# A change to a kernel

A Trainium2 kernel in raw Bass. Each change is traced through the code before it is run; then its result is given, and at the end why.

## The inputs

From the reference program:

~~~python
kernel_name = 'mk_adaln_attn_ffn_d2_seqx_r8_8de148'
~~~

The reference program's inputs, by name, type and shape:

~~~text
x: float32 [16, 128, 128]
cond_1024: float32 [16, 128]
L0_attn_key: float32 [256, 2, 128]
L0_attn_value: float32 [256, 2, 128]
L0_attn_in_proj_weight: float32 [384, 128]
L0_attn_out_weight: float32 [128, 128]
L0_cond2_weight_matrix: float32 [256, 128]
L0_cond2_W_proj: float32 [128, 128]
L0_cond2_b_proj: float32 [128]
L0_ffn_W_fc: float32 [512, 128]
L0_ffn_b_fc: float32 [512]
L0_ffn_A_fc: float32 [16, 128]
L0_ffn_B_fc: float32 [512, 16]
L0_ffn_W_proj: float32 [128, 512]
L0_ffn_b_proj: float32 [128]
L0_ffn_A_proj: float32 [16, 512]
L0_ffn_B_proj: float32 [128, 16]
L1_cond_Wx: float32 [128, 128]
L1_cond_Wh: float32 [128, 128]
L1_cond_b: float32 [128]
L1_attn_w_a: float32 [128, 128]
L1_attn_w_x: float32 [128, 128]
L1_attn_w_out: float32 [128, 64]
L1_attn_mat_v_real: float32 [64, 64]
L1_attn_mat_v_imag: float32 [64, 64]
L1_attn_last_hidden_real: float32 [64]
L1_attn_last_hidden_imag: float32 [64]
L1_cond2_Wxz: float32 [128, 128]
L1_cond2_bxz: float32 [128]
L1_cond2_Whz: float32 [128, 128]
L1_cond2_bhz: float32 [128]
L1_cond2_Wxr: float32 [128, 128]
L1_cond2_bxr: float32 [128]
L1_cond2_Whr: float32 [128, 128]
L1_cond2_bhr: float32 [128]
L1_cond2_Wxh: float32 [128, 128]
L1_cond2_bxh: float32 [128]
L1_cond2_Whh: float32 [128, 128]
L1_cond2_bhh: float32 [128]
L1_cond2_Whq: float32 [128, 128]
L1_cond2_bhq: float32 [128]
L1_ffn_Win: float32 [128, 64]
L1_ffn_bin_: float32 [64]
L1_ffn_W1: float32 [64, 16]
L1_ffn_b1: float32 [64, 16]
L1_ffn_W2: float32 [64, 16]
L1_ffn_b2: float32 [64]
L1_ffn_Wout: float32 [64, 128]
L1_ffn_bout: float32 [128]
~~~

## The kernel

This version passes the check below. Parts that the changes do not touch are left out, as marked.

~~~python
from contextlib import ExitStack
import numpy as np
import concourse.bass as bass
import concourse.mybir as mybir
F32 = mybir.dt.float32
F16 = mybir.dt.float16
BF16 = mybir.dt.bfloat16
I32 = mybir.dt.int32
ACT = mybir.ActivationFunctionType
ALU = mybir.AluOpType
AX = mybir.AxisListType
B, T, D = 16, 128, 128
TOK = B * T
NH, HD = 16, 8
F = 512
FB = F // 128
R = 16
NI = 64
NK = 8
CT = 8
CH = CT * B
NCH = T // CT
TILE = 512
NT = TOK // TILE
HB = B // 2
NEWTON_FIRST = 2
NEWTON_PER_CHUNK = 2
NEWTON_SCALED = 20
NEWTONS = 28
NEWTON_SCALE = 1.9
GROUPS = ((0, 128), (128, 384), (512, 512), (1024, 512), (1536, 512))
GROUP_AT = {0: 2, 3: 3, 6: 4}
RSQRT_MAGIC = float(0x5f3759df)
RSQRT_STEPS = 3
QMAX = 127.0
ROUND = 12582912.0
def bc(ap, axis, n):
    v = ap.unsqueeze(axis)
    return v.to_broadcast(list(v.shape[:axis]) + [n] + list(v.shape[axis + 1:]))
def build(nc, d, out):
    with ExitStack() as ctx:
        def sb(name, shape, dt=F32):
            return ctx.enter_context(nc.sbuf_tensor(name, shape, dt))
        def sem(name):
            return ctx.enter_context(nc.semaphore(name))
        psum = ctx.enter_context(nc.psum_tensor("psum", [128, 8, 512], F32))
        bank = [psum[:, i, :] for i in range(8)]
# ... lines 48 to 77 left out
        w2 = sb("w2", [128, NK])
        b2 = sb("b2", [128, 1])
        w_y = sb("w_y", [128, 128])
# ... lines 81 to 127 left out
        r_hi = sb("r_hi", [128, B], F16)
        r_lo = sb("r_lo", [128, B], F16)
        h_rnn = sb("h_rnn", [128, 2, CT, B])
# ... lines 131 to 142 left out
        xc = sb("xc", [128, 2, 3, CT + 1, HB])
# ... lines 144 to 148 left out
        s_all = sb("s_all", [128, 3, CT, B])
# ... lines 150 to 155 left out
        add = sb("add", [128, B, 2])
# ... lines 157 to 164 left out
        relu = sb("relu", [128, NK, 2 * CH])
        g_t = sb("g_t", [128, 2 * CH])
        g_s = sb("g_s", [128, 2 * CH])
# ... lines 168 to 184 left out
        (split_w, split_b, split_c, r_mm, r_h16, r_h, r_low) = (
            sem(n) for n in ("split_w", "split_b", "split_c", "r_mm", "r_h16", "r_h", "r_low"))
# ... lines 187 to 190 left out
        (g_rmm, g_zmm, g_cmm, g_rs, g_zs, g_oz, g_hs, g_rh16, g_rh, g_rlo, g_zhs, g_h16, g_h, g_hlo) = (
            sem(n) for n in ("g_rmm", "g_zmm", "g_cmm", "g_rs", "g_zs", "g_oz", "g_hs", "g_rh16", "g_rh", "g_rlo",
                             "g_zhs", "g_h16", "g_h", "g_hlo"))
        (y_pe, y_cp, i_mm, i_cp, q_re, q_mm, q_x, o_mm, g_mul, g_acc, stored) = (sem(n) for n in (
            "y_pe", "y_cp", "i_mm", "i_cp", "q_re", "q_mm", "q_x", "o_mm", "g_mul", "g_acc", "stored"))
        block = ctx.enter_context(nc.Block())
        @block.sync
        def _(sp):
            def load_x(g):
                first, n = GROUPS[g]
                at = slice(first, first + n)
                sp.dma_start(x_all[:, at], d["x"][:, at]).then_inc(ld_x[g], 16)
            load_x(0)
            for dst, src in ((w_qkv[:, :, :], "w_qkv"), (kmask[:, :], "kmask"), (w_o[:, :], "w_o")):
                sp.dma_start(dst, d[src]).then_inc(ld_att, 16)
            load_x(1)
            load_x(2)
            sp.dma_start(w_ff[:, :, :], d["w_ff"]).then_inc(ld_w, 16)
            load_x(3)
            load_x(4)
            for dst, src in ((c2_w[:, :, :], "c2_w"), (c2_b[:, :], "c2_b")):
                sp.dma_start(dst, d[src]).then_inc(ld_u, 16)
            for dst, src in ((a_ff[:, :], "a_ff"), (b_ff[:, :], "b_ff"), (bias_ff[:, :], "bias_ff")):
                sp.dma_start(dst, d[src]).then_inc(ld_ff, 16)
            sp.dma_start(w_rec[:, :, :], d["w_rec"]).then_inc(ld_rec, 16)
            for dst, src in ((w_rnn[:, :], "w_rnn"), (w_ax[:, :, :], "w_ax"),
                             (w_out2[:, :], "w_out2"), (v_ri[:, :, :], "v_ri"), (h0_ri[:, :], "h0_ri"),
                             (w_gx[:, :, :], "w_gx"), (b_gx[:, :, :], "b_gx"), (b_rnn[:, :], "b_rnn"), (w_q[:, :], "w_q"),
                             (b_q[:, :], "b_q"), (w_in[:, :], "w_in"), (b_in[:, :], "b_in"), (w1[:, :], "w1"),
                             (b1[:, :], "b1"), (w2[:, :], "w2"), (b2[:, :], "b2"), (w_y[:, :], "w_y"),
                             (b_y[:, :], "b_y")):
                sp.dma_start(dst, d[src]).then_inc(ld_l1, 16)
            with sp.Fori(0, NCH // 2) as p:
                sp.wait_ge(q_x, 2 * p + 2)
                sp.dma_start(out[:, bass.ds(p * 2 * CH, 2 * CH)],
                             x_all[:, bass.ds(p * 2 * CH, 2 * CH)]).then_inc(stored, 16)
            sp.wait_ge(stored, 16 * (NCH // 2))
        W_LOADS, U_LOADS, ATT_LOADS, FF_LOADS, V_LOADS, L1_LOADS = 16 * 1, 16 * 2, 16 * 4, 16 * 3, 16 * 2, 16 * 18
        INNER_AT = ((5, 6, 7), (0, 1, 2, 3, 4))
        @block.gpsimd
        def _(pool):
            pool.memset(ones[:, :], 1.0).then_inc(zeros_set, 1)
            pool.memset(q_par[:, :, :, :], 0.0).then_inc(zeros_set, 1)
            pool.memset(pt_par[:, :, :, :], 0.0).then_inc(zeros_set, 1)
            pool.memset(vinv_r[:, :], 0.0).then_inc(zeros_set, 1)
            pool.memset(vinv_i[:, :], 0.0).then_inc(zeros_set, 1)
            pool.memset(s_all[:, :, :, :], 0.0).then_inc(zeros_set, 1)
            pool.memset(keep[:, :, :], 0.0).then_inc(zeros_set, 1)
            def split_recurrent():
                pool.wait_ge(ld_rec, 16)
                pool.tensor_copy(w_hi[:, :, :], w_rec[:, :, :]).then_inc(split_w, 1)
                pool.wait_ge(split_w, 1)
                pool.tensor_tensor(w_lo[:, :, :], w_rec[:, :, :], w_hi[:, :, :], ALU.subtract).then_inc(split_w, 1)
                pool.wait_ge(split_w, 2)
            def split_biases():
# ... lines 246 to 248 left out
                pool.wait_ge(split_b, 2)
                pool.tensor_tensor(b_r1[:, :, :], b_gx[:, :, :], b_s[:, 0, :, :], ALU.subtract).then_inc(split_b, 1)
                pool.wait_ge(split_b, 3)
                pool.tensor_copy(b_s[:, 1, :, :], b_r1[:, :, :]).then_inc(split_b, 1)
                pool.wait_ge(split_b, 4)
                pool.tensor_tensor(b_s[:, 2, :, :], b_r1[:, :, :], b_s[:, 1, :, :], ALU.subtract).then_inc(split_b, 1)
                pool.wait_ge(split_b, 5)
            def k_heads(c, par):
# ... lines 257 to 280 left out
            run_attention(pool, attention)
            def scan_start(c2):
                pool.wait_ge(u_cp, c2 + 1)
                if isinstance(c2, int) and c2 == 0:
                    pool.tensor_copy(s_w[:, :, :], u_first[:, :, :]).then_inc(s_init, 1)
                else:
                    pool.wait_ge(s_s, 2 * c2)
                    pool.tensor_tensor(s_w[:, :, :], s_hist[:, CT - 1, :, :], u_first[:, :, :],
                                       ALU.add).then_inc(s_init, 1)
                pool.wait_ge(s_init, c2 + 1)
            def scan_step(c2, i):
                at = slice(HB * i, HB * i + HB)
                pool.tensor_tensor(m3[:, at, :, 0:2], a4[:, at, :].rearrange("p b (c k) -> p b c k", c=2),
                                   bc(s_w[:, :, :], 2, 2), ALU.mult).then_inc(s_m, 1)
                pool.wait_ge(s_m, CT * c2 + i + 1)
                pool.tensor_tensor(s_hist[:, i, :, :], m3[:, at, :, 0], m3[:, at, :, 1], ALU.add).then_inc(s_red, 1)
                if i < CT - 1:
                    pool.wait_ge(s_red, CT * c2 + i + 1)
                    pool.tensor_tensor(s_w[:, :, :], s_hist[:, i, :, :], m3[:, at, :, 2], ALU.add).then_inc(s_next, 1)
                    pool.wait_ge(s_next, (CT - 1) * c2 + i + 1)
            def scan_factors(c1):
                pool.wait_ge(a_cp, c1 + 1)
                pool.wait_ge(a_inv, 2 * c1 + 2)
                pool.wait_ge(a_root, c1 + 1)
                pool.tensor_tensor(fac_a[:, :], root[:, 0, :], inv_a[:, :], ALU.mult).then_inc(a_fac, 1)
                pool.wait_ge(a_fac, c1 + 1)
                pool.tensor_tensor(a4[:, :, 0:4:3], bc(ax[:, 0, 0, :], 2, 2), bc(fac_a[:, :], 2, 2),
                                   ALU.mult).then_inc(a_a4, 1)
                pool.tensor_tensor(a4[:, :, 2], ax[:, 0, 1, :], fac_a[:, :], ALU.mult).then_inc(a_a4, 1)
                pool.wait_ge(a_neg, c1 + 1)
                pool.tensor_tensor(a4[:, :, 1], ax_neg[:, :], fac_a[:, :], ALU.mult).then_inc(a_a4, 1)
                pool.wait_ge(a_a4, 3 * c1 + 3)
            def inner_sum(pair, kks):
                for kk in kks:
                    pool.wait_ge(q_re, NK * pair + kk + 1)
                    pool.tensor_tensor(g_t[:, :], relu[:, kk, :], bc(w2[:, kk], 1, 2 * CH),
                                       ALU.mult).then_inc(g_mul, 1)
                    pool.wait_ge(g_mul, NK * pair + kk + 1)
                    old = bc(b2[:, 0], 1, 2 * CH) if kk == 0 else g_s[:, :]
                    pool.tensor_tensor(g_s[:, :], g_t[:, :], old, ALU.add).then_inc(g_acc, 1)
                    pool.wait_ge(g_acc, NK * pair + kk + 1)
            def tick(k, par, rnn, front, scan, gru, y_, ffn, pair):
                c1, c2 = k - 1, k - 2
                if scan:
                    scan_start(c2)
                    for i in range(CT):
                        scan_step(c2, i)
                if ffn:
                    inner_sum(pair, INNER_AT[par])
                if front:
                    scan_factors(c1)
            run_ticks(pool, tick)
        ZEROS = 7
        def cond_psum(g):
            return bank[5 if g >= 2 else g][:, 0:GROUPS[g][1]]
        def fc_psum(t, k):
            return bank[2 + k] if t == 0 else bank[2 + k % 2]
        def proj_psum(t):
            return bank[6] if t < NT - 1 else bank[7]
        RELU_AT = ({0: (6,), 1: (7,)}, {4: (0,), 5: (1, 2), 6: (3, 4), 7: (5,)})
        def gate(w, par):
            return bank[2 * par + w % 2][:, CH * (w // 2):CH * (w // 2) + CH]
        @block.tensor
        def _(pe):
            pe.wait_ge(zeros_set, 1)
            def cond_sum(g):
                first, n = GROUPS[g]
                pe.wait_ge(c_prod, g + 1)
                pe.matmul(cond_psum(g), ones[:, :], prod[:, first:first + n], start=True, stop=True).then_inc(c_sum, 1)
# ... lines 350 to 368 left out
            def low_rank():
                pe.wait_ge(ld_ff, FF_LOADS)
                pe.wait_ge(s_psub, NCH)
                pe.matmul(bank[2][:, :], a_ff[:, 0:128], b_ff[:, 0:F], start=True, stop=True).then_inc(w_lora, 1)
                for k in range(FB):
# ... lines 374 to 406 left out
            def attn_o(b):
                pe.wait_ge(s_attc, b + 1)
                pe.matmul(bank[6][:, 256:384], w_o[:, :], attn_t[:, :], start=True, stop=True).then_inc(s_o, 1)
# ... lines 410 to 510 left out
            def ff_step(t, j):
                if j == 0:
                    ff_logits(t)
                if 1 <= j <= FB:
                    ff_fc(t, j - 1)
                if j > FB:
                    ff_proj(t, j - FB - 1)
                if j == CT - 1:
                    ff_proj(t, FB - 1)
# ... lines 520 to 524 left out
            def out_weights():
                pe.wait_ge(n_ev, NEWTONS)
                for k in range(2):
                    mm = pe.matmul(bank[7][:, 128 * k:128 * k + 128], v_ri[:, k, :], w_out2[0:64, :],
                                   start=True, stop=True)
                mm.then_inc(o_mm, 1)
# ... lines 531 to 533 left out
            pe.wait_ge(split_c, 2)
            def bias(ps, w, first):
                for part in range(3):
                    pe.matmul(ps, b_s[:, part, w, :], ones_b[:, :], start=(first and part == 0), stop=False,
                              skip_group_check=True)
            def rnn_in(k, par):
                pe.matmul(bank[5][:, CH * par:CH * par + CH], w_rnn[:, :], x_all[:, bass.ds(k * CH, CH)],
                          start=True, stop=False, skip_group_check=True)
            def gate_x(w, par, c):
                pe.matmul(gate(w, par), w_gx[:, w, :], x_all[:, bass.ds(c * CH, CH)], start=False,
                          stop=False, skip_group_check=True)
# ... lines 545 to 547 left out
                pe.matmul(ps, w_hi[:, w, :], hi, start=False, stop=False, skip_group_check=True)
                lo_ready()
                pe.matmul(ps, w_lo[:, w, :], lo, start=False, stop=False, skip_group_check=True)
                pe.matmul(ps, w_hi[:, w, :], lo, start=False, stop=True, skip_group_check=True).then_inc(done, 1)
            def nothing():
                pass
            def scan_ax(par, parts):
                for i in parts:
                    w, h = i // 2, i % 2
                    mm = pe.matmul(bank[4][64 * h:64 * h + 64, NI * w:NI * w + NI], w_ax[:, w, :],
                                   h_rnn[:, par, :, HB * h:HB * h + HB], start=True, stop=True)
                    if i == 7:
                        mm.then_inc(a_mm, 1)
            def scan_y(parts):
                for w in parts:
                    mm = pe.matmul(bank[6][:, 0:CH], g_out[:, w, :], s_all[:, w, :, :], start=(w == 2), stop=(w == 1))
                if 1 in parts:
                    mm.then_inc(y_mm, 1)
            def tick(k, par, rnn, front, scan, gru, y_, ffn, pair):
                c1, c2, c3, c4 = k - 1, k - 2, k - 3, k - 4
                odd = 1 - par
                for j in range(CT):
                    if gru:
# ... lines 571 to 574 left out
                        four(gate(0, odd)[:, cols], 1, hi, lo,
                             nothing if start else lambda: pe.wait_ge(g_h16, n),
                             nothing if start else lambda: pe.wait_ge(g_hlo, n), g_rmm)
                        four(gate(1, odd)[:, cols], 2, hi, lo, nothing, nothing, g_zmm)
                    if rnn:
# ... lines 580 to 582 left out
                        four(bank[5][:, CH * par + B * j:CH * par + B * j + B], 0, hi[:, :], lo[:, :],
                             nothing if start else lambda: pe.wait_ge(r_h16, m),
                             nothing if start else lambda: pe.wait_ge(r_low, m), r_mm)
                    if isinstance(k, int) and k < NT - 1:
                        ff_step(k + 1, j)
# ... lines 588 to 592 left out
                    if front and j == 1:
                        scan_ax(odd, range(6, 8))
                    if y_ and j == 2:
                        pe.wait_ge(g_h, CT * c4 + CT)
                        pe.matmul(bank[6][:, CH * par:CH * par + CH], w_q[:, :], hg[:, par, :, :, 1],
                                  start=True, stop=True).then_inc(y_pe, 1)
                    if scan and j == 4:
                        pe.wait_ge(x_cp, 2 * c2 + 2)
                        if isinstance(c2, int) and c2 == 0:
                            pe.wait_ge(v_out, 6)
                        scan_y((2,))
                    if scan and j == 6:
                        pe.wait_ge(x_1, c2 + 1)
                        gate_x(0, par, c2)
                    if front and j == 7:
                        pe.wait_ge(a_xc, c1 + 1)
                        pe.wait_ge(a_roll, c1 + 1)
                        if isinstance(c1, int) and c1 == 0:
                            pe.wait_ge(v_inv, 4)
                        pe.matmul(bank[4][:, 256:384], vinv_r[:, :], xc[:, odd, 1:3, 0:CT, :],
                                  start=True, stop=False)
                    if gru:
                        four(gate(2, odd)[:, cols], 3, rh_hi[:, :], rh_lo[:, :],
                             lambda: pe.wait_ge(g_rh16, n + 1), lambda: pe.wait_ge(g_rlo, n + 1), g_cmm)
                    if front and j == 0:
                        scan_ax(odd, range(2, 6))
                    if scan and j == 1:
                        bias(gate(0, par), 0, True)
                    if scan and j == 2:
                        bias(gate(1, par), 1, True)
                        bias(gate(2, par), 2, False)
                    if scan and j == 4:
                        pe.wait_ge(s_s, 2 * c2 + 2)
                        scan_y((0, 1))
                    if scan and j == 6:
                        gate_x(1, par, c2)
                        gate_x(2, par, c2)
                    if ffn and par == 1 and j == 3:
                        pe.wait_ge(y_cp, c4 + 1)
                        if not (isinstance(pair, int) and pair == 0):
                            pe.wait_ge(q_x, 2 * pair)
                        pe.matmul(bank[7][:, 256:512], w_in[:, :], y_g[:, :], start=True, stop=True).then_inc(i_mm, 1)
                    if ffn and par == 0 and j == 5:
                        pe.wait_ge(g_acc, NK * pair + NK)
                        pe.matmul(bank[7][:, 256:512], w_y[:, :], g_s[:, :], start=True, stop=True).then_inc(q_mm, 1)
                    if front and j == 7:
                        pe.wait_ge(a_xn, c1 + 1)
                        pe.matmul(bank[4][:, 256:384], vinv_i[:, :], xc[:, odd, 0:2, 0:CT, :],
                                  start=False, stop=True).then_inc(u_mm, 1)
                    if j == 7 and rnn is True and not (isinstance(k, int) and k == NCH - 1):
                        pe.wait_ge(r_h16, CT * k + CT)
                        rnn_in(k + 1, odd)
                    if isinstance(k, int) and k == 1 and j == CT - 1:
                        out_weights()
            pe.wait_ge(f_x, 1)
            rnn_in(0, 0)
            run_ticks(pe, tick)
        @block.scalar
        def _(act):
# ... lines 652 to 657 left out
            def element_gelu():
                act.wait_ge(ld_u, U_LOADS)
                act.wait_ge(u_1, 1)
                act.activation(u_c2[:, :], bank[7][:, 0:B], ACT.Gelu, bias=c2_b[:, 0:1]).then_inc(u_g, 1)
            def cond_exp(g):
                first, n = GROUPS[g]
                act.wait_ge(c_sub, g + 1)
                act.activation(wts[:, first:first + n], prod[:, first:first + n], ACT.Exp,
                               scale=float(D) ** -0.5).then_inc(c_exp, 1)
            def newton_ev(n):
                if n >= NEWTONS:
                    return
                act.wait_ge(n_x, n + 1)
                act.activation(xx[:, :, :], bank[7][:, 128:384], ACT.Copy).then_inc(n_ev, 1)
            def q_parts(c, par):
                for o in range(2):
                    src = bank[4][:, 0:CH].rearrange("p (g o s) -> p g o s", g=4, o=2)[:, :, o, :]
                    dst = q_par[:, par, o, :].rearrange("p (g o s) -> p g o s", g=4, o=2)[:, :, o, :]
                    act.activation(dst, src, ACT.Copy).then_inc(s_qpar, 1)
            def kv_parts(c, par):
                if not (isinstance(c, int) and c < 2):
                    act.wait_ge(s_vtb, c - 1)
                act.wait_ge(s_qkv, c + 1)
                act.activation(kv[:, par, :, :], bank[4][:, 128:384], ACT.Copy).then_inc(s_kv, 1)
# ... lines 682 to 716 left out
            def ff_gelu(t, k):
# ... lines 718 to 720 left out
                act.activation(g_ff[:, t % 2, k, :], fc_psum(t, k)[:, :], ACT.Gelu,
                               bias=bias_ff[:, k:k + 1]).then_inc(f_ge, 1)
            for k in range(FB):
                ff_gelu(0, k)
            def ff_step(t, j):
                if 2 <= j < 2 + FB:
                    ff_gelu(t, j - 2)
            act.wait_ge(ld_l1, L1_LOADS)
            act.wait_ge(h0_set, 2)
            def square_step(c1, i):
                act.wait_ge(a_y, (RSQRT_STEPS + 1) * c1 + i + 1)
                act.activation(rsq_t[:, :, :], rsq[:, :, :], ACT.Square).then_inc(a_yy, 1)
            def tick(k, par, rnn, front, scan, gru, y_, ffn, pair):
                c1, c2, c3, c4 = k - 1, k - 2, k - 3, k - 4
                odd = 1 - par
                for j in range(CT):
# ... lines 737 to 739 left out
                    if gru:
                        n = CT * c3 + j
                        act.wait_ge(g_rmm, n + 1)
                        act.activation(g_r[:, :], gate(0, odd)[:, cols], ACT.Sigmoid).then_inc(g_rs, 1)
                        act.wait_ge(g_zmm, n + 1)
                        act.activation(g_z[:, :], gate(1, odd)[:, cols], ACT.Sigmoid).then_inc(g_zs, 1)
                        act.activation(keep[:, :, 1], gate(1, odd)[:, cols], ACT.Sigmoid,
                                       scale=-1.0).then_inc(g_oz, 1)
                    if rnn:
                        m = CT * k + j
                        act.wait_ge(r_mm, m + 1)
                        ps = bank[5][:, CH * par + B * j:CH * par + B * j + B]
                        act.activation(h_rnn[:, par, j, :], ps, ACT.Tanh, bias=b_rnn[:, 0:1]).then_inc(r_h, 1)
                        act.activation(r_hi[:, :], ps, ACT.Tanh, bias=b_rnn[:, 0:1]).then_inc(r_h16, 1)
                    if front and j in (3, 4, 5):
                        square_step(c1, j - 3)
                    if front and j == 7:
                        act.wait_ge(a_xc, c1 + 1)
                        act.activation(xc[:, odd, 0, 1:CT + 1, :], xc[:, odd, 2, 1:CT + 1, :], ACT.Copy,
                                       scale=-1.0).then_inc(a_xn, 1)
                    if gru:
                        act.wait_ge(g_cmm, n + 1)
                        act.activation(add[:, :, 0], gate(2, odd)[:, cols], ACT.Tanh).then_inc(g_hs, 1)
                    if front and j == 6:
                        roll = xc[:, odd, :, 0, :]
                        if isinstance(c1, int) and c1 == 0:
                            act.activation(roll, h0_3[:, :].unsqueeze(2).to_broadcast([128, 3, HB]),
                                           ACT.Copy).then_inc(a_roll, 1)
                        else:
                            act.activation(roll, xc[:, par, :, CT, :], ACT.Copy).then_inc(a_roll, 1)
                    if scan and j in (0, 3):
                        h = j // 3
                        rows = slice(64 * h, 64 * h + 64)
                        act.activation(s_all[rows, 2, :, HB * h:HB * h + HB], xc[rows, par, 1, 1:CT + 1, :],
                                       ACT.Copy).then_inc(x_cp, 1)
                    if scan and j == 3:
                        act.wait_ge(s_red, CT * c2 + CT)
                        for h in range(2):
                            rows = slice(64 * h, 64 * h + 64)
                            act.activation(s_all[rows, 0:2, :, HB * h:HB * h + HB],
                                           s_hist[rows, :, :, :].rearrange("p t b c -> p c t b"),
                                           ACT.Copy).then_inc(s_s, 1)
                    if front and j == 1:
                        act.wait_ge(a_mm, c1 + 1)
                        act.activation(ax2[:, :, :, :], bank[4][:, 0:256], ACT.Square).then_inc(a_sq, 1)
                    if front and j == 2:
                        if not (isinstance(c1, int) and c1 == 0):
                            act.wait_ge(a_a4, 3 * c1)
                        act.activation(ax[:, :, :, :], bank[4][:, 0:256], ACT.Copy).then_inc(a_cp, 1)
                    if front and j == 4:
                        act.activation(ax_neg[:, :], ax[:, 0, 1, :], ACT.Copy, scale=-1.0).then_inc(a_neg, 1)
                    if y_ and j == 2:
                        act.wait_ge(y_pe, c4 + 1)
                        act.activation(y_g[:, CH * par:CH * par + CH], bank[6][:, CH * par:CH * par + CH],
                                       ACT.Identity, bias=b_q[:, 0:1]).then_inc(y_cp, 1)
                    if front and j == 7:
                        act.wait_ge(u_mm, c1 + 1)
                        if not (isinstance(c1, int) and c1 == 0):
                            act.wait_ge(s_next, (CT - 1) * c1)
                        u = bank[4][:, 256:384].rearrange("p (c n) -> p n c", c=2)
                        act.activation(u_first[:, :, :], u[:, 0:HB, :], ACT.Copy)
                        act.activation(m3[:, 0:NI - HB, :, 2], u[:, HB:NI, :], ACT.Copy).then_inc(u_cp, 1)
                    if ffn and par == 1 and j == 4:
                        act.wait_ge(i_mm, pair + 1)
                        act.activation(s_ff[:, :], bank[7][:, 256:512], ACT.Identity,
                                       bias=b_in[:, 0:1]).then_inc(i_cp, 1)
                        act.wait_ge(i_cp, pair + 1)
                    if ffn:
                        for kk in RELU_AT[par].get(j, ()):
                            act.activation(relu[:, kk, :], s_ff[:, :], ACT.Relu, bias=b1[:, kk:kk + 1],
                                           scale=w1[:, kk:kk + 1]).then_inc(q_re, 1)
            run_ticks(act, tick)
        @block.vector
        def _(dve):
            def weights_max():
                dve.wait_ge(w_abs, 1)
                dve.wait_ge(ld_w, W_LOADS)
                dve.tensor_reduce(wmax[:, :], wabs[:, :, :], AX.X, ALU.max).then_inc(w_max, 1)
            def weights_top():
                dve.wait_ge(w_row, 1)
                dve.tensor_reduce(wtop[:, :], bank[6][0:2, 0:128], AX.X, ALU.max).then_inc(w_top, 1)
                dve.wait_ge(w_top, 1)
                dve.tensor_scalar(wdiag[:, :], ident[0:2, 0:2], wtop[:, 0:1], None, ALU.mult).then_inc(w_diag, 1)
            def weights_scale():
# ... lines 824 to 826 left out
                dve.wait_ge(s_div, 1)
                dve.scalar_tensor_tensor(wrem[:, 1, :], wrem[:, 0, :], -QMAX - 1, top, ALU.mult, ALU.add).then_inc(s_div, 1)
                dve.wait_ge(s_div, 2)
                dve.tensor_tensor(wrem[:, 2, :], wrem[:, 1, :], wrem[:, 0, :], ALU.add).then_inc(s_div, 1)
                dve.wait_ge(s_div, 3)
                dve.scalar_tensor_tensor(wscale[:, :], wrem[:, 2, :], 1.0 / QMAX, wrem[:, 0, :],
                                         ALU.mult, ALU.add).then_inc(w_scale, 1)
                dve.wait_ge(w_scale, 1)
                dve.reciprocal(winv[:, :], wscale[:, :]).then_inc(s_div, 1)
                dve.wait_ge(s_div, 4)
            def weights_round():
                for k in range(2):
                    dve.tensor_scalar(wq[:, k, :], w_ff[:, k, :], winv[:, k:k + 1], None, ALU.mult).then_inc(w_quot, 1)
                dve.wait_ge(w_quot, 2)
                dve.tensor_scalar(wq2[:, :, :], wq[:, :, :], ROUND, ROUND, ALU.add, ALU.subtract).then_inc(q_setup, 1)
            def weights_error():
                dve.wait_ge(q_setup, 2)
# ... lines 844 to 855 left out
            def by_b(ap):
                return ap.rearrange("p (t b) -> p t b", b=B)
            def group(g):
                first, n = GROUPS[g]
                return slice(first, first + n), slice(first // B, (first + n) // B), n // B
            def cond_prod(g):
                at, _, n = group(g)
                dve.wait_ge(ld_x[g], 16)
                dve.tensor_tensor(by_b(prod[:, at]), by_b(x_all[:, at]), bc(cond[:, :], 1, n),
                                  ALU.mult).then_inc(c_prod, 1)
# ... lines 866 to 898 left out
            def residual(b):
                dve.wait_ge(s_o, b + 1)
                xb = x_all[:, bass.ds(b * CH, CH)]
                dve.tensor_tensor(xb, bank[6][:, 256:384], xb, ALU.add).then_inc(s_res, 1)
            def v_heads(c, par, k):
                dve.wait_ge(s_vrep, 2 * c + k + 1)
                dve.tensor_copy(vbd[:, par, 8 * k:8 * k + 8, :, :],
                                bank[k][:, :].rearrange("p (o h e) -> p o h e", o=8, h=8)).then_inc(s_vbd, 1)
# ... lines 907 to 1004 left out
            def ff_out(t):
                dve.wait_ge(f_pr, t + 1)
                xt = x_all[:, TILE * t:TILE * t + TILE]
                dve.scalar_tensor_tensor(xt, proj_psum(t)[:, :], bias_ff[:, FB:FB + 1], xt,
                                         ALU.add, ALU.add).then_inc(f_x, 1)
# ... lines 1010 to 1013 left out
            def ff_step(t, j):
                if j == 0 and t >= 2:
                    ff_out(t - 1)
                if j == 0:
                    ff_in(t)
            def inverse():
                dve.wait_ge(zeros_set, ZEROS)
                dve.wait_ge(n_ev, NEWTONS)
                dve.tensor_copy(vinv_r[0:64, 0:64], xx[0:64, 1, 0:64]).then_inc(v_inv, 1)
                dve.tensor_copy(vinv_r[64:128, 64:128], xx[64:128, 1, 64:128]).then_inc(v_inv, 1)
                dve.tensor_copy(vinv_i[0:64, 0:64], xx[0:64, 1, 64:128]).then_inc(v_inv, 1)
                dve.tensor_scalar(vinv_i[64:128, 64:128], xx[64:128, 1, 0:64], -1.0, None, ALU.mult).then_inc(v_inv, 1)
            def out_weights():
                dve.wait_ge(o_mm, 1)
                for h in range(2):
                    rows = slice(64 * h, 64 * h + 64)
                    dve.tensor_copy(g_out[rows, 0, :], bank[7][rows, 0:128]).then_inc(v_out, 1)
                    dve.tensor_scalar(g_out[rows, 1, :], bank[7][rows, 128:256], -1.0, None, ALU.mult).then_inc(v_out, 1)
                    dve.tensor_copy(g_out[rows, 2, :], w_out2[rows, :]).then_inc(v_out, 1)
            def magnitude(c1):
                dve.wait_ge(a_sq, c1 + 1)
                dve.tensor_tensor(mag[:, :, :], ax2[:, :, 0, :], ax2[:, :, 1, :], ALU.add).then_inc(a_mag, 1)
            def rsqrt_guess(c1):
                dve.wait_ge(a_mag, c1 + 1)
                dve.tensor_scalar(rsq[:, :, :].bitcast(I32), mag[:, :, :].bitcast(I32), -0.5, RSQRT_MAGIC,
                                  ALU.mult, ALU.add).then_inc(a_y, 1)
            def rsqrt_u(c1, i):
                dve.wait_ge(a_yy, RSQRT_STEPS * c1 + i + 1)
                dve.scalar_tensor_tensor(rsq_u[:, :, :], rsq_t[:, :, :], -0.5, mag[:, :, :],
                                         ALU.mult, ALU.mult).then_inc(a_myy, 1)
            def rsqrt_y(c1, i):
                dve.wait_ge(a_myy, RSQRT_STEPS * c1 + i + 1)
                dve.scalar_tensor_tensor(rsq[:, :, :], rsq_u[:, :, :], 1.5, rsq[:, :, :],
                                         ALU.add, ALU.mult).then_inc(a_y, 1)
            def scan_root(c1):
                dve.wait_ge(a_y, (RSQRT_STEPS + 1) * (c1 + 1))
                dve.tensor_tensor(root[:, :, :], mag[:, :, :], rsq[:, :, :], ALU.mult).then_inc(a_root, 1)
            def scan_inputs(c1, par):
                dve.wait_ge(a_root, c1 + 1)
                dve.wait_ge(a_cp, c1 + 1)
                dve.tensor_tensor(xc[:, par, 1:3, 1:CT + 1, :].rearrange("p c t b -> p c (t b)"), ax[:, 1, :, :],
                                  bc(root[:, 1, :], 1, 2), ALU.mult).then_inc(a_xc, 1)
            def a_denominator(c1):
                dve.wait_ge(a_mag, c1 + 1)
                dve.tensor_scalar(den_a[:, :], mag[:, 0, :], 1.0, None, ALU.add).then_inc(a_den, 1)
            def a_inverse(c1, half):
                dve.wait_ge(a_den, c1 + 1)
                if half == 0 and not (isinstance(c1, int) and c1 == 0):
                    dve.wait_ge(a_fac, c1)
                at = slice(NI // 2 * half, NI // 2 * half + NI // 2)
                dve.reciprocal(inv_a[:, at], den_a[:, at]).then_inc(a_inv, 1)
            def result(pair, half):
                dve.wait_ge(q_mm, pair + 1)
                at = bass.ds(pair * 2 * CH + half * CH, CH)
                dve.scalar_tensor_tensor(x_all[:, at], bank[7][:, 256 + CH * half:256 + CH * half + CH], b_y[:, 0:1],
                                         x_all[:, at], ALU.add, ALU.add).then_inc(q_x, 1)
            def tick(k, par, rnn, front, scan, gru, y_, ffn, pair):
                c1, c2, c3, c4 = k - 1, k - 2, k - 3, k - 4
                odd = 1 - par
                for j in range(CT):
# ... lines 1074 to 1079 left out
                        dve.tensor_tensor(rh[:, :], g_r[:, :], before, ALU.mult).then_inc(g_rh, 1)
                    if gru:
                        dve.wait_ge(g_rh, n + 1)
                        dve.tensor_tensor(rh_lo[:, :], rh[:, :], rh_hi[:, :], ALU.subtract).then_inc(g_rlo, 1)
                        dve.wait_ge(g_zs, n + 1)
                        dve.tensor_tensor(add[:, :, 1], g_z[:, :], before, ALU.mult).then_inc(g_zhs, 1)
                    if rnn:
                        m = CT * k + j
                        if gru:
                            dve.wait_ge(g_zhs, n + 1)
                        dve.wait_ge(r_h16, m + 1)
                        dve.tensor_tensor(r_lo[:, :], h_rnn[:, par, j, :], r_hi[:, :], ALU.subtract).then_inc(r_low, 1)
                    if isinstance(k, int) and k < NT - 1:
                        ff_step(k + 1, j)
                    if isinstance(k, int) and k == 1 and j == 6:
                        inverse()
                    if isinstance(k, int) and k == 2 and j == 0:
                        out_weights()
                    if isinstance(k, int) and k == NT - 1 and j == 0:
                        ff_out(NT - 1)
                    results = ffn and par == 1 and j == 0 and not (isinstance(pair, int) and pair == 0)
                    if front and j == 3:
                        a_denominator(c1)
                    if front and j in (4, 5):
                        a_inverse(c1, j - 4)
                    if front and j == 6:
                        scan_root(c1)
                    if gru:
                        h_new = hg[:, odd, j, :, :].rearrange("p b s -> p (b s)")
                        keep_, add_ = (v[:, :, :].rearrange("p b s -> p (b s)") for v in (keep, add))
                        if not rnn:
                            dve.wait_ge(g_zhs, n + 1)
                        dve.wait_ge(g_hs, n + 1)
                        dve.tensor_tensor_scan(hg_hi[:, :, :].rearrange("p b s -> p (b s)"), keep_, add_, 0.0,
                                               ALU.mult, ALU.add).then_inc(g_h16, 1)
                        dve.tensor_tensor_scan(h_new, keep_, add_, 0.0, ALU.mult, ALU.add).then_inc(g_h, 1)
                        dve.wait_ge(g_h, n + 1)
                        dve.tensor_tensor(hg_lo[:, :], hg[:, odd, j, :, 1], hg_hi[:, :, 1],
                                          ALU.subtract).then_inc(g_hlo, 1)
                    if results:
                        result(pair - 1, 0)
                        result(pair - 1, 1)
                    if front and j == 2:
                        magnitude(c1)
                        rsqrt_guess(c1)
                    if front and j in (3, 4, 5):
                        rsqrt_u(c1, j - 3)
                        rsqrt_y(c1, j - 3)
                    if scan and j == 5:
                        dve.wait_ge(y_mm, c2 + 1)
                        x1 = x_all[:, bass.ds(c2 * CH, CH)]
                        dve.tensor_tensor(x1, bank[6][:, 0:CH], x1, ALU.add).then_inc(x_1, 1)
                    if front and j == 6:
                        scan_inputs(c1, odd)
                    if ffn and j == CT - 2 and isinstance(k, int) and k == NCH + 4:
                        result(pair, 0)
                        result(pair, 1)
            run_ticks(dve, tick)
def run_attention(eng, attention):
    def one(c):
        attention(c, c % 2, c < NCH, c >= 1, c + 1 < NCH, c + 2 < NCH)
    for c in range(NCH + 1):
        one(c)
def run_ticks(eng, tick):
    def one(k):
        tick(k, k % 2, k < NCH, 1 <= k <= NCH, 2 <= k <= NCH + 1, 3 <= k <= NCH + 2, 4 <= k <= NCH + 3,
             5 <= k <= NCH + 4, (k - 5) // 2)
    for k in range(7):
        one(k)
    with eng.Fori(1, NCH // 2 - 3) as i:
        tick(2 * i + 5, 1, True, True, True, True, True, True, i)
        tick(2 * i + 6, 0, True, True, True, True, True, True, i)
    for k in range(NCH - 1, NCH + 5):
        one(k)
def kernel(**inputs):
# ... lines 1155 to 1204 left out
    d = {k: nc.dram_tensor("in_" + k, v.shape, mybir.dt.from_np(v.dtype), kind="ExternalInput").ap()
         for k, v in arrays.items()}
    out = nc.dram_tensor("out_t", (D, TOK), F32, kind="ExternalOutput").ap()
# ... lines 1208 to 1211 left out
~~~

## The check

Each version is built for the chip and then run in the instruction-level simulator with its race detector on. The run must end, and the outputs must be finite and agree with the reference within bounds. A version can fail by a data race, a semaphore race, a deadlock, NaN or inf, wrong values, a read of memory that it has not written, or a refusal by the build. The simulator fills memory that was never written with NaN and refuses most reads of bytes that still belong to an earlier tile.

## Change 1, to the kernel above

~~~diff
--- before.py
+++ after.py
@@ -226,7 +226,7 @@
                              x_all[:, bass.ds(p * 2 * CH, 2 * CH)]).then_inc(stored, 16)
             sp.wait_ge(stored, 16 * (NCH // 2))
         W_LOADS, U_LOADS, ATT_LOADS, FF_LOADS, V_LOADS, L1_LOADS = 16 * 1, 16 * 2, 16 * 4, 16 * 3, 16 * 2, 16 * 18
-        INNER_AT = ((5, 6, 7), (0, 1, 2, 3, 4))
+        LAST = NCH // 2 - 1
         @block.gpsimd
         def _(pool):
             pool.memset(ones[:, :], 1.0).then_inc(zeros_set, 1)
@@ -311,6 +311,8 @@
                 pool.tensor_tensor(a4[:, :, 1], ax_neg[:, :], fac_a[:, :], ALU.mult).then_inc(a_a4, 1)
                 pool.wait_ge(a_a4, 3 * c1 + 3)
             def inner_sum(pair, kks):
+                if 0 in kks and not (isinstance(pair, int) and pair == 0):
+                    pool.wait_ge(q_mm, pair)
                 for kk in kks:
                     pool.wait_ge(q_re, NK * pair + kk + 1)
                     pool.tensor_tensor(g_t[:, :], relu[:, kk, :], bc(w2[:, kk], 1, 2 * CH),
@@ -325,8 +327,10 @@
                     scan_start(c2)
                     for i in range(CT):
                         scan_step(c2, i)
-                if ffn:
-                    inner_sum(pair, INNER_AT[par])
+                if ffn and par == 0 and not (isinstance(pair, int) and pair == LAST):
+                    inner_sum(pair, range(NK // 2))
+                if ffn and par == 1 and not (isinstance(pair, int) and pair == 0):
+                    inner_sum(pair - 1, range(NK // 2, NK))
                 if front:
                     scan_factors(c1)
             run_ticks(pool, tick)
@@ -337,7 +341,7 @@
             return bank[2 + k] if t == 0 else bank[2 + k % 2]
         def proj_psum(t):
             return bank[6] if t < NT - 1 else bank[7]
-        RELU_AT = ({0: (6,), 1: (7,)}, {4: (0,), 5: (1, 2), 6: (3, 4), 7: (5,)})
+        RELU_AT = ({0: (3,), 1: (4,), 4: (5,), 5: (6,), 7: (7,)}, {4: (0,), 5: (1,), 7: (2,)})
         def gate(w, par):
             return bank[2 * par + w % 2][:, CH * (w // 2):CH * (w // 2) + CH]
         @block.tensor
@@ -551,6 +555,13 @@
                 pe.matmul(ps, w_hi[:, w, :], lo, start=False, stop=True, skip_group_check=True).then_inc(done, 1)
             def nothing():
                 pass
+            def result_mm(pair):
+                pe.wait_ge(g_acc, NK * pair + NK)
+                if isinstance(pair, int):
+                    pe.wait_ge(i_cp, min(pair + 2, LAST + 1))
+                else:
+                    pe.wait_ge(i_cp, pair + 2)
+                pe.matmul(bank[7][:, 256:512], w_y[:, :], g_s[:, :], start=True, stop=True).then_inc(q_mm, 1)
             def scan_ax(par, parts):
                 for i in parts:
                     w, h = i // 2, i % 2
@@ -596,15 +607,19 @@
                         pe.wait_ge(g_h, CT * c4 + CT)
                         pe.matmul(bank[6][:, CH * par:CH * par + CH], w_q[:, :], hg[:, par, :, :, 1],
                                   start=True, stop=True).then_inc(y_pe, 1)
-                    if scan and j == 4:
+                    if scan and j == 3:
                         pe.wait_ge(x_cp, 2 * c2 + 2)
                         if isinstance(c2, int) and c2 == 0:
                             pe.wait_ge(v_out, 6)
                         scan_y((2,))
-                    if scan and j == 6:
-                        pe.wait_ge(x_1, c2 + 1)
-                        gate_x(0, par, c2)
-                    if front and j == 7:
+                    if scan and j == 4:
+                        pe.wait_ge(s_s, 2 * c2 + 2)
+                        scan_y((0,))
+                    if scan and j == 5:
+                        bias(gate(1, par), 1, True)
+                    if scan and j == 7:
+                        gate_x(2, par, c2)
+                    if front and j == 6:
                         pe.wait_ge(a_xc, c1 + 1)
                         pe.wait_ge(a_roll, c1 + 1)
                         if isinstance(c1, int) and c1 == 0:
@@ -616,29 +631,30 @@
                              lambda: pe.wait_ge(g_rh16, n + 1), lambda: pe.wait_ge(g_rlo, n + 1), g_cmm)
                     if front and j == 0:
                         scan_ax(odd, range(2, 6))
-                    if scan and j == 1:
+                    if scan and j == 2:
                         bias(gate(0, par), 0, True)
-                    if scan and j == 2:
-                        bias(gate(1, par), 1, True)
                         bias(gate(2, par), 2, False)
                     if scan and j == 4:
-                        pe.wait_ge(s_s, 2 * c2 + 2)
-                        scan_y((0, 1))
-                    if scan and j == 6:
-                        gate_x(1, par, c2)
-                        gate_x(2, par, c2)
+                        scan_y((1,))
+                    if scan and j == 5:
+                        pe.wait_ge(x_1, c2 + 1)
+                        gate_x(0, par, c2)
                     if ffn and par == 1 and j == 3:
                         pe.wait_ge(y_cp, c4 + 1)
-                        if not (isinstance(pair, int) and pair == 0):
-                            pe.wait_ge(q_x, 2 * pair)
+                        if isinstance(pair, int) and pair >= 2:
+                            pe.wait_ge(q_x, 2 * pair - 2)
                         pe.matmul(bank[7][:, 256:512], w_in[:, :], y_g[:, :], start=True, stop=True).then_inc(i_mm, 1)
-                    if ffn and par == 0 and j == 5:
-                        pe.wait_ge(g_acc, NK * pair + NK)
-                        pe.matmul(bank[7][:, 256:512], w_y[:, :], g_s[:, :], start=True, stop=True).then_inc(q_mm, 1)
-                    if front and j == 7:
+                    if ffn and par == 0 and j == 1 and not (isinstance(pair, int) and pair == 0):
+                        result_mm(pair - 1)
+                    if ffn and par == 0 and j == 7 and isinstance(pair, int) and pair == LAST:
+                        pe.wait_ge(q_x, 2 * pair)
+                        result_mm(pair)
+                    if front and j == 6:
                         pe.wait_ge(a_xn, c1 + 1)
                         pe.matmul(bank[4][:, 256:384], vinv_i[:, :], xc[:, odd, 0:2, 0:CT, :],
                                   start=False, stop=True).then_inc(u_mm, 1)
+                    if scan and j == 6:
+                        gate_x(1, par, c2)
                     if j == 7 and rnn is True and not (isinstance(k, int) and k == NCH - 1):
                         pe.wait_ge(r_h16, CT * k + CT)
                         rnn_in(k + 1, odd)
@@ -751,27 +767,27 @@
                         ps = bank[5][:, CH * par + B * j:CH * par + B * j + B]
                         act.activation(h_rnn[:, par, j, :], ps, ACT.Tanh, bias=b_rnn[:, 0:1]).then_inc(r_h, 1)
                         act.activation(r_hi[:, :], ps, ACT.Tanh, bias=b_rnn[:, 0:1]).then_inc(r_h16, 1)
-                    if front and j in (3, 4, 5):
-                        square_step(c1, j - 3)
-                    if front and j == 7:
+                    if front and j in (2, 3, 4):
+                        square_step(c1, j - 2)
+                    if front and j == 6:
                         act.wait_ge(a_xc, c1 + 1)
                         act.activation(xc[:, odd, 0, 1:CT + 1, :], xc[:, odd, 2, 1:CT + 1, :], ACT.Copy,
                                        scale=-1.0).then_inc(a_xn, 1)
                     if gru:
                         act.wait_ge(g_cmm, n + 1)
                         act.activation(add[:, :, 0], gate(2, odd)[:, cols], ACT.Tanh).then_inc(g_hs, 1)
-                    if front and j == 6:
+                    if front and j == 5:
                         roll = xc[:, odd, :, 0, :]
                         if isinstance(c1, int) and c1 == 0:
                             act.activation(roll, h0_3[:, :].unsqueeze(2).to_broadcast([128, 3, HB]),
                                            ACT.Copy).then_inc(a_roll, 1)
                         else:
                             act.activation(roll, xc[:, par, :, CT, :], ACT.Copy).then_inc(a_roll, 1)
-                    if scan and j in (0, 3):
-                        h = j // 3
-                        rows = slice(64 * h, 64 * h + 64)
-                        act.activation(s_all[rows, 2, :, HB * h:HB * h + HB], xc[rows, par, 1, 1:CT + 1, :],
-                                       ACT.Copy).then_inc(x_cp, 1)
+                    if scan and j == 0:
+                        for h in range(2):
+                            rows = slice(64 * h, 64 * h + 64)
+                            act.activation(s_all[rows, 2, :, HB * h:HB * h + HB], xc[rows, par, 1, 1:CT + 1, :],
+                                           ACT.Copy).then_inc(x_cp, 1)
                     if scan and j == 3:
                         act.wait_ge(s_red, CT * c2 + CT)
                         for h in range(2):
@@ -786,13 +802,14 @@
                         if not (isinstance(c1, int) and c1 == 0):
                             act.wait_ge(a_a4, 3 * c1)
                         act.activation(ax[:, :, :, :], bank[4][:, 0:256], ACT.Copy).then_inc(a_cp, 1)
-                    if front and j == 4:
+                    if front and j == 3:
+                        act.wait_ge(a_cp, c1 + 1)
                         act.activation(ax_neg[:, :], ax[:, 0, 1, :], ACT.Copy, scale=-1.0).then_inc(a_neg, 1)
                     if y_ and j == 2:
                         act.wait_ge(y_pe, c4 + 1)
                         act.activation(y_g[:, CH * par:CH * par + CH], bank[6][:, CH * par:CH * par + CH],
                                        ACT.Identity, bias=b_q[:, 0:1]).then_inc(y_cp, 1)
-                    if front and j == 7:
+                    if front and j == 6:
                         act.wait_ge(u_mm, c1 + 1)
                         if not (isinstance(c1, int) and c1 == 0):
                             act.wait_ge(s_next, (CT - 1) * c1)
@@ -806,6 +823,8 @@
                         act.wait_ge(i_cp, pair + 1)
                     if ffn:
                         for kk in RELU_AT[par].get(j, ()):
+                            if not (isinstance(pair, int) and pair == 0):
+                                act.wait_ge(g_acc, NK * pair - NK + kk + 1)
                             act.activation(relu[:, kk, :], s_ff[:, :], ACT.Relu, bias=b1[:, kk:kk + 1],
                                            scale=w1[:, kk:kk + 1]).then_inc(q_re, 1)
             run_ticks(act, tick)
@@ -1062,6 +1081,19 @@
                     dve.wait_ge(a_fac, c1)
                 at = slice(NI // 2 * half, NI // 2 * half + NI // 2)
                 dve.reciprocal(inv_a[:, at], den_a[:, at]).then_inc(a_inv, 1)
+            def rnn_rest(k, par, j):
+                dve.wait_ge(r_h16, CT * k + j + 1)
+                dve.tensor_tensor(r_lo[:, :], h_rnn[:, par, j, :], r_hi[:, :], ALU.subtract).then_inc(r_low, 1)
+            def inner_last(kk):
+                dve.wait_ge(q_re, NK * LAST + kk + 1)
+                if kk == 0:
+                    dve.wait_ge(q_mm, LAST)
+                    dve.tensor_scalar(g_s[:, :], relu[:, kk, :], w2[:, kk:kk + 1], b2[:, 0:1],
+                                      ALU.mult, ALU.add).then_inc(g_acc, 1)
+                else:
+                    dve.wait_ge(g_acc, NK * LAST + kk)
+                    dve.scalar_tensor_tensor(g_s[:, :], relu[:, kk, :], w2[:, kk:kk + 1], g_s[:, :],
+                                             ALU.mult, ALU.add).then_inc(g_acc, 1)
             def result(pair, half):
                 dve.wait_ge(q_mm, pair + 1)
                 at = bass.ds(pair * 2 * CH + half * CH, CH)
@@ -1083,32 +1115,28 @@
                         dve.tensor_tensor(rh_lo[:, :], rh[:, :], rh_hi[:, :], ALU.subtract).then_inc(g_rlo, 1)
                         dve.wait_ge(g_zs, n + 1)
                         dve.tensor_tensor(add[:, :, 1], g_z[:, :], before, ALU.mult).then_inc(g_zhs, 1)
-                    if rnn:
-                        m = CT * k + j
-                        if gru:
-                            dve.wait_ge(g_zhs, n + 1)
-                        dve.wait_ge(r_h16, m + 1)
-                        dve.tensor_tensor(r_lo[:, :], h_rnn[:, par, j, :], r_hi[:, :], ALU.subtract).then_inc(r_low, 1)
+                    if rnn and not gru:
+                        rnn_rest(k, par, j)
                     if isinstance(k, int) and k < NT - 1:
                         ff_step(k + 1, j)
-                    if isinstance(k, int) and k == 1 and j == 6:
+                    if isinstance(k, int) and k == 1 and j == 4:
                         inverse()
                     if isinstance(k, int) and k == 2 and j == 0:
                         out_weights()
                     if isinstance(k, int) and k == NT - 1 and j == 0:
                         ff_out(NT - 1)
-                    results = ffn and par == 1 and j == 0 and not (isinstance(pair, int) and pair == 0)
-                    if front and j == 3:
+                    if front and j == 2:
                         a_denominator(c1)
-                    if front and j in (4, 5):
-                        a_inverse(c1, j - 4)
-                    if front and j == 6:
+                    if front and j in (3, 6):
+                        a_inverse(c1, j // 6)
+                    if front and j == 4:
+                        rsqrt_u(c1, 2)
+                    if front and j == 5:
                         scan_root(c1)
                     if gru:
                         h_new = hg[:, odd, j, :, :].rearrange("p b s -> p (b s)")
                         keep_, add_ = (v[:, :, :].rearrange("p b s -> p (b s)") for v in (keep, add))
-                        if not rnn:
-                            dve.wait_ge(g_zhs, n + 1)
+                        dve.wait_ge(g_zhs, n + 1)
                         dve.wait_ge(g_hs, n + 1)
                         dve.tensor_tensor_scan(hg_hi[:, :, :].rearrange("p b s -> p (b s)"), keep_, add_, 0.0,
                                                ALU.mult, ALU.add).then_inc(g_h16, 1)
@@ -1116,22 +1144,27 @@
                         dve.wait_ge(g_h, n + 1)
                         dve.tensor_tensor(hg_lo[:, :], hg[:, odd, j, :, 1], hg_hi[:, :, 1],
                                           ALU.subtract).then_inc(g_hlo, 1)
-                    if results:
-                        result(pair - 1, 0)
-                        result(pair - 1, 1)
-                    if front and j == 2:
+                    if rnn and gru:
+                        rnn_rest(k, par, j)
+                    if ffn and par == 0 and j in (6, 7) and not (isinstance(pair, int) and pair == 0):
+                        result(pair - 1, j - 6)
+                    if ffn and par == 0 and isinstance(pair, int) and pair == LAST:
+                        for kk in range(4) if j == 0 else RELU_AT[0].get(j, ()):
+                            inner_last(kk)
+                    if front and j == 1:
                         magnitude(c1)
                         rsqrt_guess(c1)
-                    if front and j in (3, 4, 5):
-                        rsqrt_u(c1, j - 3)
-                        rsqrt_y(c1, j - 3)
-                    if scan and j == 5:
+                    if front and j in (2, 3):
+                        rsqrt_u(c1, j - 2)
+                    if front and j in (2, 3, 4):
+                        rsqrt_y(c1, j - 2)
+                    if scan and j == 4:
                         dve.wait_ge(y_mm, c2 + 1)
                         x1 = x_all[:, bass.ds(c2 * CH, CH)]
                         dve.tensor_tensor(x1, bank[6][:, 0:CH], x1, ALU.add).then_inc(x_1, 1)
-                    if front and j == 6:
+                    if front and j == 5:
                         scan_inputs(c1, odd)
-                    if ffn and j == CT - 2 and isinstance(k, int) and k == NCH + 4:
+                    if ffn and j == CT - 1 and isinstance(k, int) and k == NCH + 4:
                         result(pair, 0)
                         result(pair, 1)
             run_ticks(dve, tick)
~~~

### Trace

1. Hunks, in order.
 - `INNER_AT` goes; `LAST = NCH // 2 - 1 = 7` arrives.
 - Pool `inner_sum` waits on `q_mm` before kk 0. Par 0 now sums kk 0..3 of `pair`, par 1 sums kk 4..7 of `pair - 1`, and the last pair is left out.
 - `RELU_AT` is respread over j.
 - PE gets `result_mm` (bank 7, 256:512). `scan_y((2,))` moves j4 to j3 and `scan_y((0,))` is split from `(1,)`. Biases, `gate_x` and the `vinv` matmuls move, and the `q_x` wait is weakened.
 - ACT: squares, `a_xn`, `a_roll`, `ax_neg` and `u_cp` move one j earlier. Both `x_cp` copies sit at j0, and relu waits on `g_acc`.
 - DVE gets `rnn_rest` and `inner_last`. Results move to par 0, j6 and j7. `inverse`, the rsqrt chain, `x_1` and `scan_inputs` come earlier.

2. Ticks: NCH = 16, so k = 0..6 are plain, the Fori runs i = 1..4 (k = 7..14), and k = 15..20 are plain. Pair 0 is k = 5, 6 and pair 7 is k = 19, 20. Pool sums pair 0 kk 0..3 at k=6 and kk 4..7 at k=7. Pair 4 is split over k=14 and k=15, pair 6 over k=18 and k=19. That is 56 `g_acc` increments by Pool. Relus issue in kk order 0,1,2 | 3,4,5,6,7, so `q_re` counts agree.

3. Does a relu overwrite a slot still being read? Pair 1 kk 0 at k=7 waits `g_acc >= 1`; pair 7 kk 7 waits `g_acc >= 56`. Each matches the sum of the same slot one pair back, so the slot is free.

4. Can Pool overwrite `g_s` before PE reads it? kk 0 waits `q_mm >= pair`. At k=8 that is 1, from `result_mm(0)` at PE k=8 j1, which needs `g_acc >= 8` (Pool k=7) and `i_cp >= 2` (ACT k=7 j4). The values come from earlier work, so there is no cycle. At k=14 the symbolic form waits `i_cp >= 5`, also met.

5. Last pair. DVE k=20 j0 `inner_last(0)` waits `q_re >= 57` and `q_mm >= 7`. PE reaches `result_mm(6)` at k=20 j1 without DVE, since gru, scan, front and y_ are off; it waits `g_acc >= 56` and `i_cp >= min(8, 8)`. DVE increments of `g_acc` (57..64) therefore follow all of Pool's, and no semaphore race appears. PE j7 waits `q_x >= 14`, supplied by `result(6, 1)` at DVE j7; `inner_last(7)` brings 64 and `result(7, *)` waits `q_mm >= 8`. The operands are F32 SBUF with `[128,1]` scalars, legal on DVE. `w2`/`b2` are loaded before ACT's `ld_l1` wait passes, and DVE comes after ACT through `q_re`.

6. Inside the Fori the `w_in` matmul has no `q_x` wait. At k=9 j3 it writes bank 7 after DVE read it in `result(0, 1)` at k=8 j7. PE k=9 j3 has already waited for `g_h16`/`g_hlo` of j2, which DVE issues after that result. The Trainium skill gives VectorE a strict FIFO, so the read has ended. At k=7 the former reader, ACT at k=5 j4, is covered by `y_cp >= c4 + 1`. This suspicion is refuted.

7. Front chain at k=8. DVE j1 does magnitude and guess; ACT j2, j3 and j4 square; DVE j2 and j3 do u and y; at j4 `rsqrt_u(c1, 2)` runs before the scan and its y after it. ACT's j4 square precedes `g_hs`, so DVE does not block its own supplier. `scan_root` at j5 waits `a_y >= 4*(c1+1)`, given by j4. `a_inverse` halves at j3 and j6 follow `a_den` at j2. PE j6 waits `a_xc` and `a_roll`, both produced at j5, and `v_inv 4` from DVE k=1 j4. Nothing loops.

8. Gates: `bias(gate(0))` with start at j2 clears bank 2*par, followed by gate 2 in other columns without start. Gate 1 has its own bank and starts at j5. `gate_x(0)` at j5 waits `x_1`, from DVE at the end of j4; gates 1 and 2 follow at j6 and j7. Order holds.

9. Bank 6 next. At j2 with `y_`, PE writes `bank[6][:, CH * par:CH * par + CH]` and increments `y_pe`; ACT reads those columns into `y_g` and increments `y_cp`. `scan_y((2,))` writes `bank[6][:, 0:CH]` with `start=(w == 2)`. For even k the columns are identical; for odd k they lie in the same bank and quadrants. Both flags are on for k = 4..17. Question: at j3, what tells PE that ACT has read the bank?

10. ACT's order in j2 at k=4: sigmoids, the `r_h`/`r_h16` tanhs, `square_step`, tanh with `g_hs`, `a_cp`, and only then `y_cp`. The read is thus ACT's last work of j2.

11. PE's printed waits before `scan_y((2,))` at j3:
 - `g_h16`, `g_hlo` at n = 8*1+3 = 11: DVE's j2 scans, which need ACT's `g_hs` of j2, ahead of the `y_g` read.
 - `r_h16`, `r_low` at m = 35: ACT's j2 tanh and the subtract behind it, also ahead of the read.
 - `x_cp >= 2*c2 + 2 = 6`: both copies now at ACT j0, earlier still.
 - `y_cp` is waited only under `ffn and par == 1 and j == 3`, later in the j3 body and only for odd ticks.
 DVE's j2 tail waits `a_yy`, from a square also ahead of the read. `g_rh16` and `g_rlo` of j3, which would depend on ACT's j3 sigmoid, are waited in the gate-2 `four`, issued after `scan_y((2,))`. Nothing printed orders the ACT read before the PE write.

12. Why the old position was safe: at j4 PE had waited for `g_h16` of DVE j3, which needed ACT's `g_hs` of j3, behind `y_cp` in ACT's FIFO. In addition `x_cp` used to have its second increment at ACT j3, also behind `y_cp`. Both covers are lost together.

13. Some tick lines around the first `four` calls in PE are left out; the printed waits show no cover, and nothing is assumed of the hidden ones. The Trainium skill's PSUM page says a TensorE write and a ScalarE read of one bank and quadrant must be kept apart by semaphores, even in disjoint columns, so odd ticks are exposed too.

14. Elsewhere: `u_first` at j6 keeps its `s_next` wait; `s_all` part 2 at ACT j0 follows the former tick's PE read through later gate waits. Both hold.

15. Weighing: the last-pair handover and the `q_x` relaxation close, and no deadlock is visible. The one open fault is `scan_y((2,))` at j3 against ACT's `y_g` read of bank 6, first possible at k=4. Timing may often hide it, yet no semaphore orders it. The forecast is a data race.

Verdict before the run: it fails with a data race (chance of passing: 13 in 100).

### Result

The version failed with a data race.

~~~text
PsumBankConflict: PSUM bank conflict (core 0): PE WRITE(psum) and the earlier Activation READ(psum) both use PSUM bank 6, partitions 0-31, and nothing orders them: the earlier instruction is Activation instruction #326 and engine PE is only synchronized with Activation instructions through #324.
Prior Instruction I-5217 : ACT Activation wait:S[y_pe]>=1 out=[dt.float32@y_g_set:[[256, 128], [1, 128]]] in=[dt.float32@psum_set+3072:[[4096, 128], [1, 128]], dt.float32@b_q_set:[[1, 128], [1, 1]], 1, 0] func=ActivationFunctionType.Identity  update:S[y_cp]++1
Current Instruction I-2850 :  PE Matmult wait:S[x_cp]>=6 out=[dt.float32@psum_set+3072:[[4096, 128], [1, 128]]] in=[dt.float32@s_all_set+256:[[384, 128], [1, 128]], dt.float32@g_out_set+256:[[384, 128], [1, 128]]] start_tensor_calc=True stop_tensor_calc=False tile_size=(128, 128) tile_position=(0, 0) 
~~~

## Trying a fix

Steps 9 to 13 name this fault. I-2850 is `scan_y((2,))` at k=4, waiting `x_cp >= 6`; I-5217, Activation #326, reads bank 6 for `y_g` and raises `y_cp`. PE is synchronized only through #324. A `y_cp` wait before the moved matmul supplies the order.

~~~diff
--- before.py
+++ after.py
@@ -610,4 +610,6 @@
                     if scan and j == 3:
                         pe.wait_ge(x_cp, 2 * c2 + 2)
+                        if y_:
+                            pe.wait_ge(y_cp, c4 + 1)
                         if isinstance(c2, int) and c2 == 0:
                             pe.wait_ge(v_out, 6)
~~~

The wait counts one `y_cp` per tick from k=4, so `c4 + 1` names this tick's read; both even and odd ticks are covered. ACT reaches that read from `y_pe` and other work of j2 or earlier, so PE at j3 blocks none of its suppliers. Ticks 2 and 3 have `y_` false. The remaining risk is a second fault in this large change, in left-out lines or the later pair handover, hidden because the first fault shows already at k=4. Chance of passing: 80 in 100.

The patched version passed the check.

The pass confirms that the missing order was `scan_y((2,))` against ACT's read of bank 6, and that no second fault reached the check; the patched version was not run on a chip. The patch cures the fault and keeps the change, giving up only the overlap of that matmul, and of PE work queued behind it, with the read. Returning the second `x_cp` copy to its old place at ACT j3 would not do while the matmul stays at j3. There the copy comes behind ACT's `g_cmm` wait of j3, which needs the gate-2 `four` that PE issues only after `scan_y((2,))`, so by the printed code PE and ACT would deadlock (not run).

## Why change 1 failed

The deciding rule is in the Trainium skill's PSUM page: two engines on one bank and quadrant need an order, and the hardware does not arbitrate, so overlapping accesses on a chip raise an error and can give wrong data. On even ticks the columns are also the same, so a late read would take the scan's partial sum (not run). Before the change, the `g_h16` wait and the second `x_cp` copy gave the order.

The trace in hindsight. The trace reached the real cause before the run. Steps 10 and 11 decided it and hold: ACT's read comes after everything in j2 that the printed PE waits reach. Step 12's two lost covers hold as well.

Step 13 left the hidden PE lines open, and the message settles that they give no cover at k=4. The last-pair handover and the relaxed `q_x` wait stay in the patched version, whose pass agrees with steps 5 and 6. The odd-tick exposure of step 13 was not reported separately; the added wait covers it too.

To carry over. When a PE write to a shared PSUM bank moves earlier, or an instruction whose semaphore it waits on does, list the last accesses to that bank and quadrant by the other engines. Check for each that some remaining wait, directly or through a third engine, reaches that access or a later compute instruction in the same engine's queue (an increment on a trailing nop is not a completion signal).
